# A change to a kernel

A Trainium2 kernel in Tile for eight cores. Each change is traced through the code before it is run; then its result is given, and at the end why.

## The inputs

From the reference program:

~~~python
kernel_name = 'mk_hybrid_d1_jaxref_r4_97bbbd'
~~~

The reference program's inputs, by name, type and shape, before any split over the cores:

~~~text
L0_attn_a_x: bfloat16 [4, 1024, 256]
L0_attn_a_w_qkv: bfloat16 [256, 768]
L0_attn_a_b_qkv: bfloat16 [768]
L0_attn_a_w_out: bfloat16 [256, 256]
L0_attn_a_b_out: bfloat16 [256]
L0_attn_b_log_dt: bfloat16 [256]
L0_attn_b_A_real_log: bfloat16 [256, 64]
L0_attn_b_A_imag: bfloat16 [256, 64]
L0_attn_b_C_real: bfloat16 [256, 64]
L0_attn_b_C_imag: bfloat16 [256, 64]
L0_attn_b_D: bfloat16 [256]
L0_attn_b_W_out: bfloat16 [256, 512]
L0_attn_b_b_out: bfloat16 [512]
L0_ffn_w_gate: bfloat16 [704, 256]
L0_ffn_w_up: bfloat16 [704, 256]
L0_ffn_w_down: bfloat16 [256, 704]
~~~

## The kernel

This version passes the check below. Parts that the changes do not touch are left out, as marked.

~~~python
import math
import concourse.bass as bass
import concourse.tile as tile
from concourse import mybir
F32 = mybir.dt.float32
BF = mybir.dt.bfloat16
I16 = mybir.dt.int16
I32 = mybir.dt.int32
A = mybir.AluOpType
ACT = mybir.ActivationFunctionType
AX = mybir.AxisListType
GROUPS = [list(range(8))]
NEG = -1.0e30
TWO_PI = 6.2831845
def input_shard_spec():
    return {"L0_ffn_w_down": (("core_a", "core_b", "hbm"), None)}
class K:
    pass
def quant(nc, pool, src, P, nb, tag, eng, split=1):
    am = pool.tile([P, nb], F32, name=tag + "_am", tag=tag + "_am")
    nc.vector.tensor_reduce(am[:], src.rearrange("p j b -> p b j"), axis=AX.X, op=A.max, apply_absolute_value=True)
    yield
    sb = pool.tile([P, nb], BF, name=tag + "_sb", tag=tag + "_sb")
    nc.vector.tensor_scalar(sb[:], am[:], 1.0 / 6.0, 1e-12, A.mult, A.max)
    yield
    rb = pool.tile([P, nb], BF, name=tag + "_rb", tag=tag + "_rb")
    nc.vector.reciprocal(rb[:], sb[:])
    yield
    xn = pool.tile([P, 16, nb], BF, name=tag + "_xn", tag=tag + "_xn")
    eng[0].tensor_tensor(xn[:], src, rb[:].unsqueeze(1).to_broadcast([P, 16, nb]), A.mult)
    yield
    c = pool.tile([P, 16, nb], BF, name=tag + "_c", tag=tag + "_c")
    nc.vector.tensor_scalar(c[:].bitcast(I16), xn[:].bitcast(I16), 0x7F80, None, A.bitwise_and)
    yield
    nc.vector.tensor_scalar(c[:], c[:], 1.0, 96.0, A.max, A.mult)
    yield
    t = pool.tile([P, 16, nb], BF, name=tag + "_t", tag=tag + "_t")
    eng[1].tensor_tensor(t[:], xn[:], c[:], A.add)
    yield
    eng[2].tensor_tensor(xn[:], t[:], c[:], A.subtract)
    yield
    if split > 1:
        n = nb // split
        o = pool.tile([P, split, 16, n], BF, name=tag + "_o", tag=tag + "_o")
        eng[3].tensor_tensor(o[:].rearrange("p i j b -> p j i b"), xn[:].rearrange("p j (i b) -> p j i b", i=split), sb[:].rearrange("p (i b) -> p i b", i=split).unsqueeze(1).to_broadcast([P, 16, split, n]), A.mult)
        yield
        return o
    eng[3].tensor_tensor(t[:], xn[:], sb[:].unsqueeze(1).to_broadcast([P, 16, nb]), A.mult)
    yield
    return t
def rsqrt_dve(nc, pool, y, v, P, n, tag):
    nc.vector.tensor_scalar(y.bitcast(I32), v.bitcast(I32), -0.5, 1597463007.0, A.mult, A.add)
    t = pool.tile([P, n], F32, name=tag + "_nt", tag=tag + "_nt")
    for _ in range(3):
        nc.vector.tensor_tensor(t[:], y, y, A.mult)
        nc.vector.tensor_tensor(t[:], t[:], v, A.mult)
        nc.vector.tensor_scalar(t[:], t[:], -0.5, 1.5, A.mult, A.add)
        nc.vector.tensor_tensor(y, y, t[:], A.mult)
def weave(*gens):
    gens = list(gens)
    while gens:
        for g in list(gens):
            if next(g, g) is g:
                gens.remove(g)
            else:
                yield
def drain(g):
    while True:
        try:
            next(g)
        except StopIteration as e:
            return e.value
def moments(nc, k, pool, src, tag):
    st = pool.tile([128, 6], F32, name=tag + "_st", tag=tag + "_st")
    nc.vector.bn_stats(st[:], src)
    yield
    mv = pool.tile([128, 2], F32, name=tag + "_mv", tag=tag + "_mv", bufs=4)
    nc.vector.bn_aggr(mv[:], st[:])
    yield
    ve = pool.tile([128, 1], F32, name=tag + "_ve", tag=tag + "_ve")
    nc.vector.tensor_scalar(ve[:], mv[:, 1:2], 1e-5, None, A.add)
    yield
    rs = pool.tile([128, 1], F32, name=tag + "_rs", tag=tag + "_rs", bufs=4)
    nc.gpsimd.tensor_tensor(rs[:], ve[:], k.mhalf[:], A.pow)
    return mv, rs
def normalise(nc, pool, src, out, mv, rs, tag):
    nb = pool.tile([128, 1], F32, name=tag + "_nb", tag=tag + "_nb")
    nc.vector.scalar_tensor_tensor(nb[:], mv[:, 0:1], -1.0, rs[:], A.mult, A.mult)
    nc.scalar.activation(out, src, ACT.Identity, bias=nb[:], scale=rs[:])
class Ffn:
    def __init__(self, nc, k, wk, xs, tanh, add, tail):
        self.nc, self.k, self.wk, self.xs, self.tanh, self.add, self.tail = nc, k, wk, xs, tanh, add, tail
        self.mv, self.rs, self.xl, self.q, self.qT, self.h, self.hq, self.hqt, self.o = ({} for _ in range(9))
    def ln1(self, c):
        if c > 3:
            return
        self.mv[c], self.rs[c] = yield from moments(self.nc, self.k, self.wk, self.xs[c], "ln")
    def ln2(self, c):
        if c > 3:
            return
        self.xl[c] = self.wk.tile([128, 16, 16], BF, name="xl", tag="xl")
        normalise(self.nc, self.wk, self.xs[c], self.xl[c][:].rearrange("p j b -> p b j"), self.mv.pop(c), self.rs.pop(c), "ln")
    def qx(self, c):
        if c > 3:
            return
        V = self.nc.vector
        self.q[c] = yield from quant(self.nc, self.wk, self.xl.pop(c)[:], 128, 16, "qx", (V, V, V, V))
    def b1(self, c):
        if c > 3:
            return
        nc, k, wk = self.nc, self.k, self.wk
        q = self.q.pop(c)
        trp = k.ps.tile([128, 2, 128], BF, name="trp", tag="tr")
        for kc in range(2):
            nc.tensor.transpose(trp[:, kc, :], q[:].rearrange("p j b -> p (j b)")[:, kc * 128:(kc + 1) * 128], k.ident[:])
        self.qT[c] = wk.tile([128, 2, 128], BF, name="qT", tag="qT")
        nc.scalar.copy(self.qT[c][:], trp[:])
    def b2(self, c, half):
        if c > 3:
            return
        nc, k, wk = self.nc, self.k, self.wk
        G = nc.gpsimd
        qT = self.qT[c]
        if half == 0:
            self.h[c] = wk.tile([128, 16, 44], BF, name="h", tag="h")
        hf = self.h[c][:].rearrange("p j b -> p (j b)")
        sl = slice(half * 352, half * 352 + 352)
        g = k.ps.tile([128, 512], F32, name="g", tag="gu")
        u = k.ps.tile([128, 512], F32, name="u", tag="gu")
        nc.tensor.matmul(g[:, :352], qT[:, 0, :], k.wrec[:, half * 4:half * 4 + 4, 0:88], start=True, stop=False, skip_group_check=True)
        for i, o in enumerate((g, u)):
            for kc in range(2):
                a0 = (kc * 2 + i) * 88
                nc.tensor.matmul(o[:, :352], qT[:, kc, :], k.wrec[:, half * 4:half * 4 + 4, a0:a0 + 88], start=kc == 0, stop=kc == 1)
        us = wk.tile([128, 352], BF, name="usb", tag="usb", bufs=4)
        if self.tanh:
            th = wk.tile([128, 352], F32, name="thf", tag="thf", bufs=2)
            nc.scalar.activation(th[:], g[:, :352], ACT.Tanh, scale=0.5)
            nc.scalar.activation(us[:], u[:, :352], ACT.Copy, scale=0.5)
            sg = wk.tile([128, 352], BF, name="sgf", tag="gsb", bufs=2)
            nc.vector.scalar_tensor_tensor(sg[:], th[:], 1.0, g[:, :352], A.add, A.mult)
        else:
            sg = wk.tile([128, 352], BF, name="sg", tag="gsb", bufs=2)
            nc.scalar.activation(sg[:], g[:, :352], ACT.Silu)
            nc.scalar.copy(us[:], u[:, :352])
        G.tensor_tensor(hf[:, sl], sg[:], us[:], A.mult)
    def c(self, c):
        V, G = self.nc.vector, self.nc.gpsimd
        self.qT.pop(c)
        self.hqt[c] = yield from quant(self.nc, self.wk, self.h.pop(c)[:], 128, 44, "qh", (V, V, V, G))
    def d1(self, c):
        nc, k, wk = self.nc, self.k, self.wk
        hqf = self.hqt.pop(c)[:].rearrange("p j b -> p (j b)")
        trh = k.ps.tile([128, 6, 128], BF, name="trh", tag="trh")
        for i in range(6):
            w = 128 if i < 5 else 64
            nc.tensor.transpose(trh[:w, i, :], hqf[:, i * 128:i * 128 + w], k.ident[:])
        hT = wk.tile([128, 6, 128], BF, name="hT", tag="hT")
        nc.scalar.copy(hT[:, :5, :], trh[:, :5, :])
        nc.scalar.copy(hT[:64, 5, :], trh[:64, 5, :])
        self.o[c] = o = k.ps.tile([128, 256], F32, name="o", tag="o")
        for i in range(6):
            w = 128 if i < 5 else 64
            nc.tensor.matmul(o[:], hT[:w, i, :], k.drec[:w, :, i * 32:i * 32 + 32], start=i == 0, stop=i == 5)
    def e1(self, c):
        if c >= 0:
            yield from self.add(c, self.o.pop(c))
    def e2(self, c):
        if c >= 0:
            self.tail(c)
    def head(self, c):
        self.b1(c)
        self.b2(c, 0)
        self.b2(c, 1)
    def loop(self):
        for c in range(4):
            self.ln2(c + 2)
            h = self.c(c)
            l, x = self.ln1(c + 3), self.qx(c + 2)
            for _ in range(4):
                next(h)
                next(l, None)
            drain(l)
            self.head(c + 1)
            for _ in range(4):
                next(h)
                next(x, None)
            drain(h)
            drain(weave(self.e1(c - 1), x))
            self.e2(c - 1)
            self.d1(c)
        drain(self.e1(3))
        self.e2(3)
def s4_load(nc, k, ins, pw, pid):
    k.ld = pw.tile([32, 1], BF, name="ld")
    k.raw = pw.tile([32, 4, 64], BF, name="raw")
    k.drow = k.pk.tile([1, 32], BF, name="drow")
    q = nc.sync
    for kk in range(2):
        rows = bass.ds(pid * 16 + 128 * kk, 16)
        ps_ = slice(16 * kk, 16 * kk + 16)
        q.dma_start(k.ld[ps_, :], ins["L0_attn_b_log_dt"][rows].unsqueeze(1))
        q.dma_start(k.drow[:, ps_], ins["L0_attn_b_D"][rows].unsqueeze(0))
        for i, n in enumerate(("A_real_log", "A_imag", "C_real", "C_imag")):
            q.dma_start(k.raw[ps_, i, :], ins["L0_attn_b_" + n][rows, :])
def s4_prep_exp(nc, k, pw):
    k.dt = pw.tile([32, 1], F32, name="dt")
    nc.scalar.activation(k.dt[:], k.ld[:], ACT.Exp)
    k.ar = pw.tile([32, 64], F32, name="ar")
    nc.scalar.activation(k.ar[:], k.raw[:, 0, :], ACT.Exp)
def s4_prep(nc, k, pw):
    raw, dt, ar = k.raw, k.dt, k.ar
    D = nc.vector
    ai = pw.tile([32, 64], F32, name="ai")
    ex = pw.tile([32, 2, 64], F32, name="ex")
    k.mag = mag = pw.tile([32, 2, 64], F32, name="mag")
    k.ph = ph = pw.tile([32, 4, 64], F32, name="ph")
    tmp = pw.tile([32, 4, 64], F32, name="tmp")
    MG = 12582912.0
    k.inv = pw.tile([32, 64], F32, name="inv")
    sq = pw.tile([32, 64], F32, name="sq")
    D.tensor_copy(ai[:], raw[:, 1, :])
    D.tensor_scalar(ar[:], ar[:], -1.0, None, A.mult)
    D.tensor_scalar(ph[:, 0, :], ai[:], dt[:], 1.0 / (2 * math.pi), A.mult, A.mult)
    D.tensor_scalar(ex[:, 0, :], ar[:], dt[:], None, A.mult)
    D.tensor_scalar(tmp[:, 0, :], ph[:, 0, :], MG, -MG, A.add, A.add)
    D.tensor_scalar(ex[:, 1, :], ex[:, 0, :], 32.0, None, A.mult)
    D.tensor_tensor(ph[:, 0, :], ph[:, 0, :], tmp[:, 0, :], A.subtract)
    nc.scalar.activation(mag[:], ex[:], ACT.Exp)
    D.tensor_tensor(k.inv[:], ar[:], ar[:], A.mult)
    D.tensor_scalar(ph[:, 2, :], ph[:, 0, :], 32.0, None, A.mult)
    D.tensor_scalar(ph[:, 1, :], ph[:, 0, :], 0.25, None, A.add)
    D.tensor_tensor(sq[:], ai[:], ai[:], A.mult)
    D.tensor_scalar(ph[:, 3, :], ph[:, 2, :], 0.25, None, A.add)
    D.tensor_scalar(tmp[:, 1:3, :], ph[:, 1:3, :], MG, -MG, A.add, A.add)
    D.tensor_tensor(sq[:], sq[:], k.inv[:], A.add)
    D.tensor_scalar(tmp[:, 3, :], ph[:, 3, :], MG, -MG, A.add, A.add)
    D.tensor_tensor(ph[:, 1:4, :], ph[:, 1:4, :], tmp[:, 1:4, :], A.subtract)
    D.tensor_scalar(sq[:], sq[:], 0.5, None, A.mult)
    D.reciprocal(k.inv[:], sq[:])
    k.sn = pw.tile([32, 4, 64], F32, name="sn")
    k.sv = (ar, ai, mag, k.sn)
def s4_prep1(nc, k, pw):
    V = nc.gpsimd
    raw = k.raw
    ar, ai, mag, sn = k.sv
    S = pw.tile([32, 4, 128], F32, name="S")
    er = pw.tile([32, 2, 64], F32, name="er")
    V.tensor_tensor(er[:, 0, :], mag[:, 0, :], sn[:, 1, :], A.mult)
    V.tensor_tensor(er[:, 1, :], mag[:, 0, :], sn[:, 0, :], A.mult)
    em = pw.tile([32, 64], F32, name="em")
    V.tensor_scalar(em[:], er[:, 0, :], -1.0, None, A.add)
    T = [pw.tile([32, 64], F32, name=f"ct{i}") for i in range(6)]
    def cmul(o_r, o_i, xr, xi, yr, yi, conj):
        V.tensor_tensor(T[0][:], xr, yr, A.mult)
        V.tensor_tensor(T[1][:], xi, yi, A.mult)
        V.tensor_tensor(o_r, T[0][:], T[1][:], A.add if conj else A.subtract)
        V.tensor_tensor(T[0][:], xi, yr, A.mult)
        V.tensor_tensor(T[1][:], xr, yi, A.mult)
        V.tensor_tensor(o_i, T[0][:], T[1][:], A.subtract if conj else A.add)
    cmul(T[2][:], T[3][:], raw[:, 2, :], raw[:, 3, :], em[:], er[:, 1, :], False)
    cmul(T[4][:], T[5][:], T[2][:], T[3][:], ar[:], ai[:], True)
    V.tensor_tensor(S[:, 2, 64:128], T[4][:], k.inv[:], A.mult)
    V.tensor_tensor(S[:, 3, 64:128], T[5][:], k.inv[:], A.mult)
# ... lines 265 to 270 left out
    k.S = S
def s4_prep2(nc, k, pw, ps):
    D, V, S, drow = nc.vector, nc.gpsimd, k.S, k.drow
    tp = ps.tile([128, 4, 32], F32, name="tp", tag="prep")
    for i in range(4):
        nc.tensor.transpose(tp[:, i, :], S[:, i, :], k.identf[:])
    w = pw.tile([128, 2, 32], F32, name="w")
    D.tensor_copy(w[:], tp[:, 0:2, :])
    yield
    TR = pw.tile([128, 32, 32], F32, name="TR")
    TI = pw.tile([128, 32, 32], F32, name="TI")
    D.tensor_copy(TR[:, 31, :], tp[:, 2, :])
    yield
    D.tensor_copy(TI[:, 31, :], tp[:, 3, :])
    yield
    t1 = [pw.tile([128, 16, 32], F32, name=f"t1{i}") for i in range(2)]
    t2 = [pw.tile([128, 16, 32], F32, name=f"t2{i}") for i in range(2)]
    cur = w
    for s in range(5):
        m = 1 << s
        if s < 4:
            nw = pw.tile([128, 2, 32], F32, name=f"w{s}")
            a = pw.tile([128, 2, 32], F32, name=f"wa{s}")
            D.tensor_tensor(a[:], cur[:], cur[:], A.mult)
            yield
            D.tensor_tensor(nw[:, 0, :], a[:, 0, :], a[:, 1, :], A.subtract)
            yield
            D.scalar_tensor_tensor(nw[:, 1, :], cur[:, 0, :], 2.0, cur[:, 1, :], A.mult, A.mult)
            yield
        wr = cur[:, 0, :].unsqueeze(1).to_broadcast([128, m, 32])
        wi = cur[:, 1, :].unsqueeze(1).to_broadcast([128, m, 32])
        src, dst = slice(32 - m, 32), slice(32 - 2 * m, 32 - m)
        for i, (T, a1, a2, op) in enumerate(((TR, wr, wi, A.subtract), (TI, wi, wr, A.add))):
            e = D if s == 4 and i == 0 else V
            e.tensor_tensor(t1[i][:, :m, :], TR[:, src, :], a1, A.mult)
            yield
            e.tensor_tensor(t2[i][:, :m, :], TI[:, src, :], a2, A.mult)
            yield
            e.tensor_tensor(T[:, dst, :], t1[i][:, :m, :], t2[i][:, :m, :], op)
            yield
        if s < 4:
            cur = nw
    TB = k.pk.tile([128, 2, 32, 32], BF, name="TB")
    nc.scalar.copy(TB[:, 0], TR[:])
    yield
    V.tensor_copy(TB[:, 1], TI[:])
    yield
    PB = k.pk.tile([64, 2, 32, 32], BF, name="PB")
    nc.sync.dma_start(PB[:], TB[64:128])
    k.TB, k.PB, k.drow = TB, PB, drow
def s4_kernel(nc, k, pw, ps):
    D = nc.vector
    TB, PB, drow = k.TB, k.PB, k.drow
    kd = k.kd
    zz = pw.tile([32, 128], BF, name="zz")
    D.memset(zz[:], 0.0)
    nc.sync.dma_start(kd[:, 1024:1152], zz[:])
    dz = pw.tile([1, 32, 32], BF, name="dz")
    D.memset(dz[:], 0.0)
    D.tensor_copy(dz[:, :, 31], drow[:])
    e31 = pw.tile([1, 32], BF, name="e31")
    D.memset(e31[:], 0.0)
    D.memset(e31[:, 31:32], 1.0)
    ksb = pw.tile([32, 32, 32], BF, name="ksb")
    for hh in range(2):
        kp = ps.tile([32, 16, 32], F32, name="kp", tag="o")
        hs = slice(hh * 16, hh * 16 + 16)
        for j in range(16):
            h = hh * 16 + j
            for ri in range(2):
                nc.tensor.matmul(kp[:, j, :], PB[:, ri, :, h], TB[0:64, ri, :, h], start=j == 0 and ri == 0, stop=False, skip_group_check=True)
        nc.tensor.matmul(kp[:], e31[:], dz[:, hs, :], start=False, stop=True, skip_group_check=True)
        nc.scalar.copy(ksb[:, hs, :], kp[:])
        nc.sync.dma_start(kd[hs, 0:1024].rearrange("h (a b) -> a h b", a=32), ksb[:, hs, :])
    base = kd[:, :]
    for q in range(8):
        src = bass.AP(base.tensor, base.offset + q * 4 * 1152, [[1, 128], [1152, 4], [1, 1024]])
        nc.sync.dma_start(k.G[:, q * 4:q * 4 + 4, :], src)
def ffn_weights(nc, k, pw, wgu, wd):
    D, g = nc.vector, nc.gpsimd
    wp = pw.tile([88, 16, 32], BF, name="wp")
    D.tensor_copy(wp[:].rearrange("p j (i b) -> p i j b", i=2), wgu[:].rearrange("p i (b j) -> p i j b", j=16))
    yield
    k.qw = yield from quant(nc, pw, wp[:], 88, 32, "qw", (D, D, D, D), split=2)
def ffn_weights_d(nc, k, pw, wgu, wd):
    D, g = nc.vector, nc.gpsimd
    wdp = pw.tile([32, 16, 44], BF, name="wdp")
    D.tensor_copy(wdp[:], wd[:].rearrange("p (b j) -> p j b", j=16))
    yield
    k.qd = yield from quant(nc, pw, wdp[:], 32, 44, "qd", (D, D, D, D))
    k.dsend = pw.tile([128, 6, 32], BF, name="dsend")
    g.memset(k.dsend[:], 0.0)
    yield
def ffn_weights_send(nc, tc, k, pw, ps):
    wsend, dsend = pw.tile([128, 2, 2, 88], BF, name="wsend"), k.dsend
    tp = ps.tile([128, 4, 128], BF, name="wtp", tag="prep")
    for i in range(2):
        for kc in range(2):
            nc.tensor.transpose(tp[:, kc * 2 + i, :88], k.qw[:, i].rearrange("p j b -> p (j b)")[:, kc * 128:kc * 128 + 128], k.ident[:88, :88])
    nc.scalar.copy(wsend[:].rearrange("p a b c -> p (a b) c"), tp[:, :, :88])
    qf = k.qd[:].rearrange("p j b -> p (j b)")
    tp = ps.tile([128, 6, 32], BF, name="dtp", tag="prep")
    for i in range(6):
        w = 128 if i < 5 else 64
        nc.tensor.transpose(tp[:w, i, :], qf[:, i * 128:i * 128 + w], k.ident[:32, :32])
    nc.scalar.copy(dsend[:, 0:5, :], tp[:, 0:5, :])
    nc.scalar.copy(dsend[:64, 5, :], tp[:64, 5, :])
    wrec, drec = k.wrec, k.drec
    cm = tc.collective(replica_groups=GROUPS, shared_outs=[wrec[:], drec[:]], sems=2)
    cc = cm.__enter__()
    cc.remote_dma_broadcast_einops(wrec[:], wsend[:].rearrange("p a b c -> p (a b c)"), remote_sem=cc.sems[0], repeat="R p f -> S p R f")
    cc.remote_dma_broadcast_einops(drec[:], dsend[:].rearrange("p a b -> p (a b)"), remote_sem=cc.sems[1], repeat="R p f -> S p R f")
    def arrive():
        cc.wait_inc(cc.sems[0], 16, acquire=[wrec[:]])
        cc.wait_inc(cc.sems[1], 16, acquire=[drec[:]])
        cm.__exit__(None, None, None)
    return arrive
def attention_front(nc, k, at, ps, xb, xh, w, prep):
    D, g = nc.vector, nc.gpsimd
    ident = k.ident
    mv = at.tile([128, 5, 2], F32, name="l1mv")
    D.memset(mv[:, 4, :], 1.0)
    for c in range(5):
        P = 128 if c < 4 else 64
        st = at.tile([128, 6], F32, name="l1st", tag="l1st", bufs=5)
        D.bn_stats(st[:P, :], xb[:, c, :] if c < 4 else xh[:])
        D.bn_aggr(mv[:P, c, :], st[:P, :])
    ve = at.tile([128, 5], F32, name="l1ve")
    rs = at.tile([128, 5], F32, name="l1rs")
    D.tensor_scalar(ve[:], mv[:, :, 1], 1e-5, None, A.add)
    g.tensor_tensor(rs[:], ve[:], k.mhalf[:].to_broadcast([128, 5]), A.pow)
    xnT = at.tile([128, 2, 576], BF, name="xnT")
    s4_prep_exp(nc, k, k.pw)
    for c in range(5):
        P = 128 if c < 4 else 64
        xn = at.tile([128, 256], BF, name="xn", tag="xn", bufs=5)
        D.tensor_scalar(xn[:P, :], xb[:, c, :] if c < 4 else xh[:], mv[:P, c, 0:1], rs[:P, c:c + 1], A.subtract, A.mult)
        tp = ps.tile([128, 2, 128], BF, name="xtp", tag="big")
        for kc in range(2):
            nc.tensor.transpose(tp[:, kc, :P], xn[:P, kc * 128:kc * 128 + 128], ident[:P, :P])
        if c < 4:
            nc.scalar.copy(xnT[:, :, 32 + c * 128:160 + c * 128], tp[:])
        else:
            nc.scalar.copy(xnT[:, :, 0:32], tp[:, :, 0:32])
            nc.scalar.copy(xnT[:, :, 544:576], tp[:, :, 32:64])
    s4_prep(nc, k, k.pw)
    QT = at.tile([128, 2, 512], BF, name="QT")
    KT = at.tile([128, 2, 576], BF, name="KT")
    k.KT, k.xnT, k.QT = KT, xnT, QT
    for gi in range(2):
        qp = ps.tile([128, 512], F32, name="qp", tag="big")
        for kc in range(2):
            nc.tensor.matmul(qp[:], w.qkv[:, kc, gi * 128:gi * 128 + 128], xnT[:, kc, 32:544], start=kc == 0, stop=kc == 1)
        nc.scalar.activation(QT[:, gi, :], qp[:], ACT.Identity, bias=w.bqk[:, gi:gi + 1])
        for hf in range(2):
            kp = ps.tile([128, 512], F32, name="kp2", tag="big")
            for kc in range(2):
                nc.tensor.matmul(kp[:, :288], w.qkv[:, kc, 256 + gi * 128:384 + gi * 128], xnT[:, kc, hf * 288:hf * 288 + 288], start=kc == 0, stop=kc == 1)
            D.tensor_scalar(KT[:, gi, hf * 288:hf * 288 + 288], kp[:, :288], w.bqk[:, 2 + gi:3 + gi], None, A.add)
        drain(query_blocks(nc, k, gi, 0))
    nc.scalar.activation(k.sn[:], k.ph[:], ACT.Sin, scale=TWO_PI)
    nc.scalar.activation(k.junk[:], k.ident[0:1, 0:1], ACT.Exp)
def query_blocks(nc, k, gi, half):
    b = slice(half * 8, half * 8 + 8)
    src = k.QT[:, gi, half * 256:half * 256 + 256].rearrange("p (b q) -> p b q", q=32)
    for h in range(8):
        o = k.Qbd[:, gi, b, h, :]
        if h >= 6:
            nc.scalar.activation(o, src, ACT.Copy, scale=k.hsel[:, h:h + 1])
        else:
            nc.vector.tensor_scalar(o, src, k.hsel[:, h:h + 1], None, A.mult)
            yield
class Attention:
    def __init__(self, nc, k, at, ps, xb, w):
        self.nc, self.k, self.at, self.ps, self.xb, self.w = nc, k, at, ps, xb, w
        self.nm, self.ov, self.pt, self.on, self.oT = {}, {}, {}, {}, {}
    def value(self, b):
        nc, k, w = self.nc, self.k, self.w
        vp = self.ps.tile([128, 256], F32, name="vp", tag="big")
        for kc in range(2):
            nc.tensor.matmul(vp[:], k.xnT[:, kc, b * 64:b * 64 + 128], w.qkv[:, kc, 512:768], start=kc == 0, stop=kc == 1)
        nc.scalar.copy(k.Vt[b][:, :, 0:16], vp[:].rearrange("p (h d) -> p h d", d=16))
    def bias(self):
        nc, w = self.nc, self.w
        bp = self.ps.tile([1, 256], F32, name="bp", tag="o")
        for kc in range(2):
            nc.tensor.matmul(bp[:], w.bv[:, kc:kc + 1], w.wo[:, kc, :], start=kc == 0, stop=kc == 1)
        nc.vector.tensor_tensor(w.bo[:], w.bo[:], bp[:], A.add)
    def peak(self, c, bb):
        if c > 3:
            return
        nc, k, Qbd, KT = self.nc, self.k, self.k.Qbd, self.k.KT
        if bb == 0:
            self.nm[c] = self.at.tile([128, 16], BF, name="nm", tag="nm", bufs=2)
        sp = self.ps.tile([128, 512], F32, name="sp", tag="big")
        t0 = c * 128 + bb * 32
        for j in range(4):
            gi, hh = j // 2, j % 2
            nc.tensor.matmul(sp[:, j * 96:j * 96 + 96], Qbd[:, gi, c * 4 + bb, hh * 4:hh * 4 + 4, :].rearrange("p h q -> p (h q)"), KT[:, gi, t0:t0 + 96], start=j == 0, stop=False, skip_group_check=True)
        edge = k.eF if (c, bb) == (0, 0) else (k.eL if (c, bb) == (3, 3) else None)
        if edge is not None:
            nc.tensor.matmul(sp[:, :384], k.ones1, edge[:].unsqueeze(1).to_broadcast([1, 4, 96]), start=False, stop=False, skip_group_check=True)
        nc.tensor.matmul(sp[:, :384], k.ident[:], k.mk[:].unsqueeze(1).to_broadcast([128, 4, 96]), start=False, stop=True, skip_group_check=True)
        nc.vector.tensor_reduce(self.nm[c][:, bb * 4:bb * 4 + 4], sp[:, :384].rearrange("p (h k) -> p h k", h=4), axis=AX.X, op=A.max, negate=True)
    def turn(self, c):
        if c > 3:
            return
        nc, k = self.nc, self.k
        tpm = self.ps.tile([128, 128], BF, name="tpm", tag="tr")
        nc.tensor.transpose(tpm[32:48, :], self.nm.pop(c)[:], k.ident[:])
        nc.scalar.copy(k.RM[c % 2][32:48, :], tpm[32:48, :])
    def scores(self, c, i):
# ... lines 483 to 485 left out
        st = self.ps.tile([128, 512], F32, name="st", tag="big")
# ... lines 487 to 494 left out
        pt = self.at.tile([128, 8, 2, 32], BF, name="pt", tag="pt", bufs=4)
        nc.scalar.activation(pt[:].rearrange("p h b q -> p b h q"), st[:].rearrange("p (b h q) -> p b h q", b=2, h=8), ACT.Exp, scale=0.25)
        self.pt[c, i] = pt
    def mix(self, c, i):
        nc, k = self.nc, self.k
        if i == 0:
            self.ov[c] = self.ps.tile([128, 16, 17], F32, name="ov", tag="ov")
        bb, gi = i // 2, i % 2
        pt = self.pt.pop((c, i))
        for h in range(8):
            nc.tensor.matmul(self.ov[c][bb * 64:bb * 64 + 64, gi * 8 + h, :], pt[:, h].rearrange("p b q -> p (b q)"), k.Vt[2 * c + bb][:, gi * 8 + h, :], start=True, stop=True, skip_group_check=True)
    def norm(self, c):
        nc = self.nc
        ov = self.ov.pop(c)
        rc = self.at.tile([128, 16], F32, name="rc", tag="rc", bufs=2)
        nc.vector.reciprocal(rc[:], ov[:, :, 16])
        self.on[c] = self.at.tile([128, 16, 16], BF, name="on", tag="on", bufs=2)
        nc.vector.tensor_tensor(self.on[c][:], ov[:, :, 0:16], rc[:].unsqueeze(2).to_broadcast([128, 16, 16]), A.mult)
    def out1(self, c):
        if c < 0:
            return
        nc, k = self.nc, self.k
        on = self.on.pop(c)
        tp = self.ps.tile([128, 2, 128], BF, name="otp", tag="tr")
        for kc in range(2):
            nc.tensor.transpose(tp[:, kc, :], on[:].rearrange("p h d -> p (h d)")[:, kc * 128:kc * 128 + 128], k.ident[:])
        self.oT[c] = self.at.tile([128, 2, 128], BF, name="oT", tag="oT", bufs=2)
        nc.scalar.copy(self.oT[c][:], tp[:])
    def out2(self, c):
        if c < 0:
            return
        nc, k, w = self.nc, self.k, self.w
        oT = self.oT.pop(c)
        op = self.ps.tile([128, 256], F32, name="op", tag="o")
        for kc in range(2):
            nc.tensor.matmul(op[:], oT[:, kc, :], w.wo[:, kc, :], start=kc == 0, stop=False)
        nc.tensor.matmul(op[:], k.ones1, w.bo[:], start=False, stop=True)
        nc.vector.tensor_tensor(k.x[:, c, :], op[:], self.xb[:, c, :], A.add)
    def chunk(self, c, slot):
        self.scores(c, 0)
        self.scores(c, 1)
        self.peak(c + 1, 0)
        slot(0)
        self.mix(c, 0)
        self.peak(c + 1, 1)
        slot(1)
        self.scores(c, 2)
        self.mix(c, 1)
        self.peak(c + 1, 2)
        slot(2)
        self.scores(c, 3)
        self.peak(c + 1, 3)
        slot(3)
        self.mix(c, 2)
        self.out1(c - 1)
        self.turn(c + 1)
        if c < 3:
            self.value(2 * c + 2)
            self.value(2 * c + 3)
        self.mix(c, 3)
        self.norm(c)
        self.out2(c - 1)
        slot(4)
def kernel(tc, ins, outs):
# ... lines 559 to 563 left out
    k.kd = nc.dram_tensor("kd", [32, 1152], BF)
# ... lines 565 to 567 left out
    with (
        tc.tile_pool(name="cp", bufs=1) as cp,
        tc.tile_pool(name="at", bufs=1) as at,
        tc.tile_pool(name="pk", bufs=1) as pk,
        nc.allow_low_precision("bf16 kernel"),
        nc.allow_non_contiguous_dma(reason="small tables"),
    ):
        BUFS = {"big": 3, "tr": 1, "ov": 2, "o": 1, "prep": 1}
        BUFS2 = {"gu": 4, "tr": 1, "trh": 1, "o": 2}
        class Banks:
            def __init__(self, pool, bufs):
                self.pool, self.bufs = pool, bufs
            def tile(self, shape, dt, name, tag):
                return self.pool.tile(shape, dt, name=name, tag=tag, bufs=self.bufs[tag])
        psa_cm = tc.tile_pool(name="psa", bufs=1, space=bass.MemoryType.PSUM)
        ps = Banks(psa_cm.__enter__(), BUFS)
        k.ps = ps
        w = K()
        pw_cm = tc.tile_pool(name="pw", bufs=1)
        pw = pw_cm.__enter__()
        k.pk = pk
        xb = cp.tile([128, 4, 256], BF, name="xb")
        xv = xf[bass.ds(pid * 512, 512), :].rearrange("(c p) d -> p c d", p=128)
        nc.sync.dma_start(xb[:], xv)
        xh = at.tile([64, 256], BF, name="xh")
        nc.sync.dma_start(xh[0:32, :], xf[bass.ds(((pid + 7) % 8) * 512 + 480, 32), :])
        nc.sync.dma_start(xh[32:64, :], xf[bass.ds(((pid + 1) % 8) * 512, 32), :])
        w.qkv = at.tile([128, 2, 768], BF, name="wqkv")
        nc.scalar.dma_start(w.qkv[:], ins["L0_attn_a_w_qkv"].rearrange("(k p) n -> p k n", p=128))
        w.bqk = at.tile([128, 4], BF, name="bqk")
        nc.scalar.dma_start(w.bqk[:], ins["L0_attn_a_b_qkv"][0:512].rearrange("(c p) -> p c", p=128))
        w.bv = at.tile([128, 2], BF, name="bv")
        nc.scalar.dma_start(w.bv[:], ins["L0_attn_a_b_qkv"][512:768].rearrange("(c p) -> p c", p=128))
        s4_load(nc, k, ins, pw, pid)
        wgu = pw.tile([88, 2, 256], BF, name="wgu")
# ... lines 603 to 606 left out
        wd = pw.tile([32, 704], BF, name="wd")
        nc.sync.dma_start(wd[:], ins["L0_ffn_w_down"][:, :])
        w.wo = at.tile([128, 2, 256], BF, name="wo")
        nc.scalar.dma_start(w.wo[:], ins["L0_attn_a_w_out"].rearrange("(k p) n -> p k n", p=128))
        w.bo = at.tile([1, 256], BF, name="bo")
        nc.scalar.dma_start(w.bo[:], ins["L0_attn_a_b_out"][:].unsqueeze(0))
        ws4 = cp.tile([128, 2, 512], BF, name="ws4")
        nc.scalar.dma_start(ws4[:], ins["L0_attn_b_W_out"].rearrange("(k p) n -> p k n", p=128))
        b4 = cp.tile([1, 512], BF, name="b4")
        nc.scalar.dma_start(b4[:], ins["L0_attn_b_b_out"][:].unsqueeze(0))
        k.Qbd = at.tile([128, 2, 16, 8, 32], BF, name="Qbd", tag="Qbd")
        k.hsel = at.tile([128, 8], F32, name="hsel")
# ... lines 619 to 621 left out
        k.junk = cp.tile([1, 1], F32, name="junk")
        k.mhalf = cp.tile([128, 1], F32, name="mhalf")
        g.memset(k.mhalf[:], -0.5)
        k.ident = cp.tile([128, 128], BF, name="ident")
        g.memset(k.ident[:], 0.0)
        g.affine_select(out=k.ident[:], in_=k.ident[:], compare_op=A.not_equal, fill=1.0, base=0, pattern=[[-1, 128]], channel_multiplier=1)
        k.ones512 = cp.tile([1, 512], BF, name="ones512")
        g.memset(k.ones512[:], 1.0)
        k.ones1 = k.ones512[:, 0:128].unsqueeze(2).rearrange("p a b -> p (a b)")
        k.Vt = [at.tile([128, 16, 17], BF, name=f"V{i}") for i in range(8)]
        for t_ in k.Vt:
            g.memset(t_[:, :, 16:17], 1.0)
        par = vpid % 2
        def masks():
            k.mk = at.tile([128, 96], BF, name="mk")
            g.memset(k.mk[:], 0.0)
            for p0 in range(0, 128, 32):
                v = k.mk[p0:p0 + 32, :]
                g.affine_select(out=v, in_=v, compare_op=A.is_ge, fill=NEG, base=0, pattern=[[1, 96]], channel_multiplier=-1)
                g.affine_select(out=v, in_=v, compare_op=A.is_ge, fill=NEG, base=64, pattern=[[-1, 96]], channel_multiplier=1)
            e2 = at.tile([1, 2, 2, 96], BF, name="e2")
            g.memset(e2[:], 0.0)
            g.memset(e2[:, 0, 0, 0:32], NEG)
            g.memset(e2[:, 1, 1, 64:96], NEG)
            k.eF = at.tile([1, 96], BF, name="eF")
            k.eL = at.tile([1, 96], BF, name="eL")
            g.tensor_copy(k.eF[:], e2[:, 0, bass.ds(par, 1), :].rearrange("p o f -> p (o f)"))
            g.tensor_copy(k.eL[:], e2[:, 1, bass.ds(par, 1), :].rearrange("p o f -> p (o f)"))
            g.tensor_copy(k.kF[:, 0:32], k.eF[:, 0:32])
            g.tensor_copy(k.kL[:, 96:128], k.eL[:, 64:96])
            m32 = at.tile([32, 2, 128], BF, name="m32")
            g.memset(m32[:], 0.0)
            for i in range(2):
                g.affine_select(out=m32[:, i], in_=m32[:, i], compare_op=A.is_ge, fill=NEG, base=-32 * i, pattern=[[1, 128]], channel_multiplier=-1)
                g.affine_select(out=m32[:, i], in_=m32[:, i], compare_op=A.is_ge, fill=NEG, base=64 + 32 * i, pattern=[[-1, 128]], channel_multiplier=1)
            g.memset(k.EM[32:64].bitcast(F32), 0.0)
            k.m32 = m32
        def masks_late():
            nc.scalar.copy(k.EM[32:48], k.ident[32:48, 32:48].unsqueeze(2).to_broadcast([16, 16, 128]))
            for t_ in k.RM:
                nc.vector.tensor_copy(t_[0:32, :].rearrange("p (h q) -> p h q", h=4), k.ident[0:32, 0:32].unsqueeze(1).to_broadcast([32, 4, 32]))
            for i in range(2):
                nc.vector.tensor_copy(k.EM[0:32, i * 8:i * 8 + 8].rearrange("p (b g) k -> p b g k", b=2), k.m32[:].unsqueeze(2).to_broadcast([32, 2, 4, 128]))
        k.identf = cp.tile([32, 32], F32, name="identf")
        g.tensor_copy(k.identf[:], k.ident[:32, :32])
        flip = cp.tile([128, 128], BF, name="flip")
        g.memset(flip[:], 0.0)
        g.affine_select(out=flip[:], in_=flip[:], compare_op=A.not_equal, fill=1.0, base=-127, pattern=[[1, 128]], channel_multiplier=1)
        k.x = cp.tile([128, 4, 256], F32, name="x")
        x = [k.x[:, c, :] for c in range(4)]
        k.wrec = cp.tile([128, 8, 4 * 88], BF, name="wrec")
        k.drec = cp.tile([128, 8, 192], BF, name="drec")
        warm = at.tile([128, 512], BF, name="warm")
        k.pw = pw
        k.kF = at.tile([1, 128], BF, name="kF")
        k.kL = at.tile([1, 128], BF, name="kL")
        k.EM = at.tile([128, 16, 128], BF, name="EM")
        k.RM = [at.tile([128, 128], BF, name=f"RM{i}") for i in range(2)]
        e_ = mybir.EngineType
        manual = tc.manual_schedule(engines={e_.PE, e_.Activation, e_.DVE})
        manual.__enter__()
        nc.vector.memset(warm[:].bitcast(F32), 0.0)
        nc.vector.memset(k.kF[:], 0.0)
        nc.vector.memset(k.kL[:], 0.0)
        for t_ in k.RM:
            nc.vector.memset(t_[:].bitcast(F32), 0.0)
        nc.vector.memset(k.EM[64:128].bitcast(F32), 0.0)
        wps = ps.tile([128, 512], F32, name="wps", tag="big")
        for i in range(25):
            nc.tensor.matmul(wps[:], warm[:, 0:128], warm[:], start=True, stop=True, skip_group_check=True)
        attention_front(nc, k, at, ps, xb, xh, w, None)
        masks()
        inner = tc.manual_schedule(engines={e_.Pool})
        inner.__enter__()
        t = Attention(nc, k, at, ps, xb, w)
        for bb in range(4):
            t.peak(0, bb)
        masks_late()
        t.value(0)
        t.turn(0)
        t.value(1)
        s4_prep1(nc, k, pw)
        qb = weave(query_blocks(nc, k, 0, 1), query_blocks(nc, k, 1, 1))
        p2 = s4_prep2(nc, k, pw, ps)
        pf = weave(ffn_weights(nc, k, pw, wgu, wd), ffn_weights_d(nc, k, pw, wgu, wd))
        def take(g, n):
            for _ in range(n):
                if next(g, g) is g:
                    break
        def slot0(i):
            take(qb, 4)
            if i == 4:
                drain(qb)
                take(pf, 4)
        t.chunk(0, slot0)
        t.bias()
        def slot1(i):
            take(pf, (2, 2, 0, 4, 4)[i])
            if i == 1:
                take(p2, 6)
            if i == 3:
                take(p2, 9)
            if i == 4:
                take(p2, 9)
        t.chunk(1, slot1)
        def slot2(i):
            if i == 0:
                drain(pf)
                take(p2, 6)
            elif i == 1:
                take(p2, 3)
            elif i == 3:
                drain(p2)
                k.arrive = ffn_weights_send(nc, tc, k, pw, ps)
        t.chunk(2, slot2)
        k.arrive()
        pw_cm.__exit__(None, None, None)
        with (
            tc.tile_pool(name="gp", bufs=1, reuse_waits="tile") as gp,
            tc.tile_pool(name="wk", bufs=2, reuse_waits="tile") as wk,
        ):
            k.G = gp.tile([128, 32, 1024], BF, name="G")
            us = cp.tile([128, 8, 4, 32], BF, name="us")
            m3 = {}
            def add1(c, o):
                nc.vector.tensor_tensor(x[c], o[:], x[c], A.add)
                yield
                m3[c] = yield from moments(nc, k, wk, x[c].rearrange("p (k s i) -> p s k i", k=2, s=8), "ln3")
            def tail1(c):
                normalise(nc, wk, x[c].rearrange("p (k s i) -> p s k i", k=2, s=8), us[:, :, c, :].rearrange("p s (k i) -> p s k i", k=2), *m3.pop(c), "ln3")
            f = Ffn(nc, k, wk, x, False, add1, tail1)
            def slot3(i):
                if i == 0:
                    drain(f.ln1(0))
                elif i == 1:
                    drain(f.ln1(1))
                    f.ln2(0)
                elif i == 3:
                    f.ln2(1)
                    drain(weave(f.qx(0), f.qx(1)))
            t.chunk(3, slot3)
            psa_cm.__exit__(None, None, None)
            psb_cm = tc.tile_pool(name="psb", bufs=1, space=bass.MemoryType.PSUM, reuse_waits="tile")
            k.ps = ps = t.ps = Banks(psb_cm.__enter__(), BUFS2)
            f.b1(0)
            f.b2(0, 0)
            t.out1(3)
            f.b2(0, 1)
            t.out2(3)
            drain(f.ln1(2))
            s4_kernel(nc, k, pk, ps)
            f.loop()
            ur = cp.tile([128, 8, 128], BF, name="ur")
            with tc.collective(replica_groups=GROUPS, shared_outs=[ur[:]], sems=1) as cc:
# ... lines 776 to 779 left out
            ys = [cp.tile([128, 8, 4, 16], BF, name=f"ys{i}") for i in range(2)]
            yrs = [cp.tile([128, 8, 64], BF, name=f"yr{i}") for i in range(2)]
            for hh in range(2):
                yp = ps.tile([128, 16, 4, 8], F32, name="yp", tag="gu")
                for j in range(16):
                    h = hh * 16 + j
                    for d in range(8):
                        nc.tensor.matmul(yp[:, j, :, d:8], k.G[:, h, 896 - d * 128:1024 - d * 128], uv[:, :, 0:8 - d, h], start=d == 0, stop=d == 7, skip_group_check=True)
                nc.scalar.activation(ys[hh][:].rearrange("p (b w) c h -> p h b (w c)", w=2), yp[:], ACT.Gelu_apprx_tanh)
                with tc.collective(replica_groups=GROUPS, shared_outs=[yrs[hh][:]], sems=1) as cc:
                    cc.remote_dma_broadcast_einops(yrs[hh][:], ys[hh][:].rearrange("p s c h -> p s (c h)"), remote_sem=cc.sems[0], rearrange="R p S f -> S p R f")
                    cc.wait_inc(cc.sems[0], 16, acquire=[yrs[hh][:]])
            yc = [cp.tile([128, 4, 8, 16], BF, name=f"yc{i}") for i in range(2)]
            for hh in range(2):
                nc.vector.tensor_copy(yc[hh][:], yrs[hh][:].rearrange("p s (c h) -> p c s h", c=4))
            def glu(c):
                yT = wk.tile([128, 2, 128], BF, name="yT", tag="yT")
                zp = ps.tile([128, 512], F32, name="zp", tag="gu")
                for hh in range(2):
                    tp = ps.tile([128, 128], BF, name="ytp", tag="tr" if hh else "trh")
                    nc.tensor.transpose(tp[:], yc[hh][:, c].rearrange("p s h -> p (s h)"), flip[:])
                    nc.scalar.copy(yT[:, hh, :], tp[:])
                    nc.tensor.matmul(zp[:], yT[:, hh, :], ws4[:, hh, :], start=hh == 0, stop=False)
                nc.tensor.matmul(zp[:], k.ones1, b4[:], start=False, stop=True)
                th = wk.tile([128, 256], F32, name="th", tag="th")
                nc.scalar.activation(th[:], zp[:, 256:512], ACT.Tanh, scale=0.5)
                t1 = wk.tile([128, 256], F32, name="t1g", tag="t1g")
                nc.vector.scalar_tensor_tensor(t1[:], th[:], 1.0, zp[:, 0:256], A.add, A.mult)
                nc.vector.scalar_tensor_tensor(x[c], t1[:], 0.5, x[c], A.mult, A.add)
            fs = cp.tile([128, 4, 256], BF, name="fs")
            ev = at.tile([128, 4, 8, 256], BF, name="ev", tag="Qbd")
            every = [ev[:, i] for i in range(4)]
            with tc.collective(replica_groups=GROUPS, shared_outs=every, sems=4) as cc:
                def arrive(c):
                    if c >= 0:
                        cc.wait_inc(cc.sems[c], 16, acquire=[every[c]])
                        nc.sync.dma_start(out[:, :].rearrange("(r c p) d -> c p r d", c=4, p=128)[c], every[c])
                def add2(c, o):
                    nc.vector.tensor_tensor(fs[:, c, :], o[:], x[c], A.add)
                    yield
                    cc.remote_dma_broadcast_einops(every[c], fs[:, c, :], remote_sem=cc.sems[c], repeat="R p f -> S p R f")
                def tail2(c):
                    arrive(c - 1)
                f = Ffn(nc, k, wk, x, True, add2, tail2)
                glu(0)
                drain(f.ln1(0))
                glu(1)
                f.ln2(0)
                drain(weave(f.qx(0), f.ln1(1)))
                f.ln2(1)
                f.head(0)
                glu(2)
                drain(weave(f.qx(1), f.ln1(2)))
                glu(3)
                f.loop()
                arrive(3)
            inner.__exit__(None, None, None)
            manual.__exit__(None, None, None)
            psb_cm.__exit__(None, None, None)
~~~

## The check

Each version is built for the chip and then run in the instruction-level simulator with its race detector on. The run must end, and the outputs must be finite and agree with the reference within bounds. A version can fail by a data race, a semaphore race, a deadlock, NaN or inf, wrong values, a read of memory that it has not written, or a refusal by the build. The simulator fills memory that was never written with NaN and refuses most reads of bytes that still belong to an earlier tile. Tile gives a tile its slot at its first write; tiles of one tag take their slots in the order in which the code first writes them, while other ready work may be reordered; a deadlock over slots is found when the kernel is built.

## Change 1, to the kernel above

~~~diff
--- before.py
+++ after.py
@@ -90,7 +90,7 @@
 class Ffn:
     def __init__(self, nc, k, wk, xs, tanh, add, tail):
         self.nc, self.k, self.wk, self.xs, self.tanh, self.add, self.tail = nc, k, wk, xs, tanh, add, tail
-        self.mv, self.rs, self.xl, self.q, self.qT, self.h, self.hq, self.hqt, self.o = ({} for _ in range(9))
+        self.mv, self.rs, self.xl, self.q, self.qT, self.h, self.hq, self.hqt, self.o, self.hT = ({} for _ in range(10))
     def ln1(self, c):
         if c > 3:
             return
@@ -149,6 +149,8 @@
         self.qT.pop(c)
         self.hqt[c] = yield from quant(self.nc, self.wk, self.h.pop(c)[:], 128, 44, "qh", (V, V, V, G))
     def d1(self, c):
+        if c < 0:
+            return
         nc, k, wk = self.nc, self.k, self.wk
         hqf = self.hqt.pop(c)[:].rearrange("p j b -> p (j b)")
         trh = k.ps.tile([128, 6, 128], BF, name="trh", tag="trh")
@@ -158,6 +160,12 @@
         hT = wk.tile([128, 6, 128], BF, name="hT", tag="hT")
         nc.scalar.copy(hT[:, :5, :], trh[:, :5, :])
         nc.scalar.copy(hT[:64, 5, :], trh[:64, 5, :])
+        self.hT[c] = hT
+    def d2(self, c):
+        if c < 0:
+            return
+        nc, k, wk = self.nc, self.k, self.wk
+        hT = self.hT.pop(c)
         self.o[c] = o = k.ps.tile([128, 256], F32, name="o", tag="o")
         for i in range(6):
             w = 128 if i < 5 else 64
@@ -168,27 +176,28 @@
     def e2(self, c):
         if c >= 0:
             self.tail(c)
-    def head(self, c):
-        self.b1(c)
-        self.b2(c, 0)
-        self.b2(c, 1)
     def loop(self):
         for c in range(4):
             self.ln2(c + 2)
-            h = self.c(c)
-            l, x = self.ln1(c + 3), self.qx(c + 2)
+            self.e2(c - 2)
+            h, l, x = self.c(c), self.ln1(c + 3), self.qx(c + 2)
             for _ in range(4):
                 next(h)
                 next(l, None)
             drain(l)
-            self.head(c + 1)
+            self.b2(c + 1, 0)
+            self.d1(c - 1)
+            self.b2(c + 1, 1)
+            self.d2(c - 1)
             for _ in range(4):
                 next(h)
                 next(x, None)
             drain(h)
             drain(weave(self.e1(c - 1), x))
-            self.e2(c - 1)
-            self.d1(c)
+            self.b1(c + 2)
+        self.e2(2)
+        self.d1(3)
+        self.d2(3)
         drain(self.e1(3))
         self.e2(3)
 def s4_load(nc, k, ins, pw, pid):
@@ -271,7 +280,7 @@
     k.S = S
 def s4_prep2(nc, k, pw, ps):
     D, V, S, drow = nc.vector, nc.gpsimd, k.S, k.drow
-    tp = ps.tile([128, 4, 32], F32, name="tp", tag="prep")
+    tp = ps.tile([128, 4, 32], F32, name="tp", tag="o")
     for i in range(4):
         nc.tensor.transpose(tp[:, i, :], S[:, i, :], k.identf[:])
     w = pw.tile([128, 2, 32], F32, name="w")
@@ -285,31 +294,34 @@
     yield
     t1 = [pw.tile([128, 16, 32], F32, name=f"t1{i}") for i in range(2)]
     t2 = [pw.tile([128, 16, 32], F32, name=f"t2{i}") for i in range(2)]
-    cur = w
+    ws = [w]
+    for s in range(4):
+        cur = ws[s]
+        nw = pw.tile([128, 2, 32], F32, name=f"w{s}")
+        a = pw.tile([128, 2, 32], F32, name=f"wa{s}")
+        D.tensor_tensor(a[:], cur[:], cur[:], A.mult)
+        yield
+        D.scalar_tensor_tensor(nw[:, 1, :], cur[:, 0, :], 2.0, cur[:, 1, :], A.mult, A.mult)
+        yield
+        D.tensor_tensor(nw[:, 0, :], a[:, 0, :], a[:, 1, :], A.subtract)
+        yield
+        ws.append(nw)
     for s in range(5):
         m = 1 << s
-        if s < 4:
-            nw = pw.tile([128, 2, 32], F32, name=f"w{s}")
-            a = pw.tile([128, 2, 32], F32, name=f"wa{s}")
-            D.tensor_tensor(a[:], cur[:], cur[:], A.mult)
-            yield
-            D.tensor_tensor(nw[:, 0, :], a[:, 0, :], a[:, 1, :], A.subtract)
-            yield
-            D.scalar_tensor_tensor(nw[:, 1, :], cur[:, 0, :], 2.0, cur[:, 1, :], A.mult, A.mult)
-            yield
-        wr = cur[:, 0, :].unsqueeze(1).to_broadcast([128, m, 32])
-        wi = cur[:, 1, :].unsqueeze(1).to_broadcast([128, m, 32])
+        wr = ws[s][:, 0, :].unsqueeze(1).to_broadcast([128, m, 32])
+        wi = ws[s][:, 1, :].unsqueeze(1).to_broadcast([128, m, 32])
         src, dst = slice(32 - m, 32), slice(32 - 2 * m, 32 - m)
         for i, (T, a1, a2, op) in enumerate(((TR, wr, wi, A.subtract), (TI, wi, wr, A.add))):
-            e = D if s == 4 and i == 0 else V
+            e = D if s >= 3 and i == 0 else V
             e.tensor_tensor(t1[i][:, :m, :], TR[:, src, :], a1, A.mult)
-            yield
+            if e is D:
+                yield
             e.tensor_tensor(t2[i][:, :m, :], TI[:, src, :], a2, A.mult)
-            yield
+            if e is D:
+                yield
             e.tensor_tensor(T[:, dst, :], t1[i][:, :m, :], t2[i][:, :m, :], op)
-            yield
-        if s < 4:
-            cur = nw
+            if e is D:
+                yield
     TB = k.pk.tile([128, 2, 32, 32], BF, name="TB")
     nc.scalar.copy(TB[:, 0], TR[:])
     yield
@@ -363,13 +375,13 @@
     yield
 def ffn_weights_send(nc, tc, k, pw, ps):
     wsend, dsend = pw.tile([128, 2, 2, 88], BF, name="wsend"), k.dsend
-    tp = ps.tile([128, 4, 128], BF, name="wtp", tag="prep")
+    tp = ps.tile([128, 4, 128], BF, name="wtp", tag="o")
     for i in range(2):
         for kc in range(2):
             nc.tensor.transpose(tp[:, kc * 2 + i, :88], k.qw[:, i].rearrange("p j b -> p (j b)")[:, kc * 128:kc * 128 + 128], k.ident[:88, :88])
     nc.scalar.copy(wsend[:].rearrange("p a b c -> p (a b) c"), tp[:, :, :88])
     qf = k.qd[:].rearrange("p j b -> p (j b)")
-    tp = ps.tile([128, 6, 32], BF, name="dtp", tag="prep")
+    tp = ps.tile([128, 6, 32], BF, name="dtp", tag="o")
     for i in range(6):
         w = 128 if i < 5 else 64
         nc.tensor.transpose(tp[:w, i, :], qf[:, i * 128:i * 128 + w], k.ident[:32, :32])
@@ -414,6 +426,7 @@
             nc.scalar.copy(xnT[:, :, 0:32], tp[:, :, 0:32])
             nc.scalar.copy(xnT[:, :, 544:576], tp[:, :, 32:64])
     s4_prep(nc, k, k.pw)
+    k.spin(2)
     QT = at.tile([128, 2, 512], BF, name="QT")
     KT = at.tile([128, 2, 576], BF, name="KT")
     k.KT, k.xnT, k.QT = KT, xnT, QT
@@ -427,6 +440,7 @@
             for kc in range(2):
                 nc.tensor.matmul(kp[:, :288], w.qkv[:, kc, 256 + gi * 128:384 + gi * 128], xnT[:, kc, hf * 288:hf * 288 + 288], start=kc == 0, stop=kc == 1)
             D.tensor_scalar(KT[:, gi, hf * 288:hf * 288 + 288], kp[:, :288], w.bqk[:, 2 + gi:3 + gi], None, A.add)
+        k.spin(4)
         drain(query_blocks(nc, k, gi, 0))
     nc.scalar.activation(k.sn[:], k.ph[:], ACT.Sin, scale=TWO_PI)
     nc.scalar.activation(k.junk[:], k.ident[0:1, 0:1], ACT.Exp)
@@ -572,7 +586,7 @@
         nc.allow_low_precision("bf16 kernel"),
         nc.allow_non_contiguous_dma(reason="small tables"),
     ):
-        BUFS = {"big": 3, "tr": 1, "ov": 2, "o": 1, "prep": 1}
+        BUFS = {"big": 4, "tr": 1, "ov": 2, "o": 1}
         BUFS2 = {"gu": 4, "tr": 1, "trh": 1, "o": 2}
         class Banks:
             def __init__(self, pool, bufs):
@@ -657,7 +671,7 @@
             g.memset(k.EM[32:64].bitcast(F32), 0.0)
             k.m32 = m32
         def masks_late():
-            nc.scalar.copy(k.EM[32:48], k.ident[32:48, 32:48].unsqueeze(2).to_broadcast([16, 16, 128]))
+            nc.vector.tensor_copy(k.EM[32:48], k.ident[32:48, 32:48].unsqueeze(2).to_broadcast([16, 16, 128]))
             for t_ in k.RM:
                 nc.vector.tensor_copy(t_[0:32, :].rearrange("p (h q) -> p h q", h=4), k.ident[0:32, 0:32].unsqueeze(1).to_broadcast([32, 4, 32]))
             for i in range(2):
@@ -686,17 +700,20 @@
         for t_ in k.RM:
             nc.vector.memset(t_[:].bitcast(F32), 0.0)
         nc.vector.memset(k.EM[64:128].bitcast(F32), 0.0)
-        wps = ps.tile([128, 512], F32, name="wps", tag="big")
-        for i in range(25):
-            nc.tensor.matmul(wps[:], warm[:, 0:128], warm[:], start=True, stop=True, skip_group_check=True)
+        wps = ps.tile([128, 512], F32, name="wps", tag="o")
+        def spin(n):
+            for i in range(n):
+                nc.tensor.matmul(wps[:], warm[:, 0:128], warm[:], start=True, stop=True, skip_group_check=True)
+        k.spin = spin
+        spin(25)
         attention_front(nc, k, at, ps, xb, xh, w, None)
         masks()
         inner = tc.manual_schedule(engines={e_.Pool})
         inner.__enter__()
         t = Attention(nc, k, at, ps, xb, w)
+        masks_late()
         for bb in range(4):
             t.peak(0, bb)
-        masks_late()
         t.value(0)
         t.turn(0)
         t.value(1)
@@ -709,32 +726,26 @@
                 if next(g, g) is g:
                     break
         def slot0(i):
-            take(qb, 4)
+            take(qb, (3, 3, 0, 2, 4)[i])
             if i == 4:
                 drain(qb)
-                take(pf, 4)
+                take(p2, 6)
+                take(pf, 2)
         t.chunk(0, slot0)
         t.bias()
         def slot1(i):
-            take(pf, (2, 2, 0, 4, 4)[i])
-            if i == 1:
-                take(p2, 6)
-            if i == 3:
-                take(p2, 9)
-            if i == 4:
-                take(p2, 9)
+            take(weave(p2, pf), (3, 3, 0, 5, 5)[i])
         t.chunk(1, slot1)
         def slot2(i):
-            if i == 0:
+            if i < 2:
+                take(pf, 4)
+            elif i == 2:
                 drain(pf)
-                take(p2, 6)
-            elif i == 1:
-                take(p2, 3)
             elif i == 3:
+                k.arrive = ffn_weights_send(nc, tc, k, pw, ps)
+            else:
                 drain(p2)
-                k.arrive = ffn_weights_send(nc, tc, k, pw, ps)
         t.chunk(2, slot2)
-        k.arrive()
         pw_cm.__exit__(None, None, None)
         with (
             tc.tile_pool(name="gp", bufs=1, reuse_waits="tile") as gp,
@@ -752,24 +763,25 @@
             f = Ffn(nc, k, wk, x, False, add1, tail1)
             def slot3(i):
                 if i == 0:
-                    drain(f.ln1(0))
+                    k.arrive()
+                    drain(weave(f.ln1(0), f.ln1(1)))
                 elif i == 1:
-                    drain(f.ln1(1))
                     f.ln2(0)
+                    f.ln2(1)
                 elif i == 3:
-                    f.ln2(1)
+                    s4_kernel(nc, k, pk, ps)
                     drain(weave(f.qx(0), f.qx(1)))
             t.chunk(3, slot3)
             psa_cm.__exit__(None, None, None)
             psb_cm = tc.tile_pool(name="psb", bufs=1, space=bass.MemoryType.PSUM, reuse_waits="tile")
             k.ps = ps = t.ps = Banks(psb_cm.__enter__(), BUFS2)
             f.b1(0)
+            drain(f.ln1(2))
             f.b2(0, 0)
             t.out1(3)
             f.b2(0, 1)
             t.out2(3)
-            drain(f.ln1(2))
-            s4_kernel(nc, k, pk, ps)
+            f.b1(1)
             f.loop()
             ur = cp.tile([128, 8, 128], BF, name="ur")
             with tc.collective(replica_groups=GROUPS, shared_outs=[ur[:]], sems=1) as cc:
@@ -827,9 +839,12 @@
                 f.ln2(0)
                 drain(weave(f.qx(0), f.ln1(1)))
                 f.ln2(1)
-                f.head(0)
+                f.b1(0)
                 glu(2)
                 drain(weave(f.qx(1), f.ln1(2)))
+                f.b2(0, 0)
+                f.b2(0, 1)
+                f.b1(1)
                 glu(3)
                 f.loop()
                 arrive(3)
~~~

### Trace

1. Hunks in order.
 - `Ffn.__init__`: adds dict `hT`, ten names for ten dicts.
 - `d1`/`d2`: `d1` is split after the `hT` copies; `d2` holds the `o` matmuls. SBUF tag `hT`, PSUM tags `trh` and `o`.
 - `loop`: `head` is removed; `b1`, `d1`, `d2` and `e2` move.
 - `s4_prep2`: `tp` goes to tag `o`; the powers are built first in `ws`; `s >= 3` with `i == 0` goes to DVE; fewer yields.
 - `ffn_weights_send`: `wtp` and `dtp` go to tag `o`.
 - `attention_front`: `k.spin(2)` and `k.spin(4)`.
 - `BUFS`: `big` 4, `prep` gone.
 - `masks_late`: one copy moves to DVE, and the call moves before `peak`.
 - `wps`: tag `o`, written by `spin`.
 - `slot0..slot3`: redistributed; `k.arrive()` moves after the `pw` exit; `s4_kernel` moves into chunk 3.
 - Second `Ffn` prologue: `b1`, `b2`, `b1`.

2. PSUM space. `BUFS` gives 4+1+2+1 = 8 banks, and `BUFS2` is 4+1+1+2 = 8. The tenants of `o` in psa are `wps` 2048 B, `tp` 4*32*4 = 512 B, `bp` 1024 B, `op` 1024 B, `wtp` 4*128*2 = 1024 B, `dtp` 384 B and `kp` 16*32*4 = 2048 B. Each fits a bank. No `tag="prep"` remains among the printed lines, so `self.bufs[tag]` finds its key.

3. Can one slot for `o` in psa lock up? First writes come in this order.
 - `wps`: its last access is the second `k.spin(4)`, at gi = 1, before chunk 0.
 - `tp`: first written by `take(p2, 6)` in `slot0(4)`. Its readers are the copies to `w`, `TR[:, 31]` and `TI[:, 31]`, at yields 1, 2 and 3. All are issued inside that take.
 - `bp`: `t.bias()` comes next and its reader follows directly.
 - `op` of c = 0: in chunk 1, read in the same call.
 - `wtp` then `dtp`: `slot2(3)`; the ACT copy of `wtp` precedes the first `dtp` transpose. Then `op` of c = 1 in the same chunk.
 - Two `kp`: `slot3(3)`, each read by `nc.scalar.copy(ksb[:, hs, :], kp[:])`. Then `op` of c = 2.
 Every tenant's last access is written before the next tenant's first write, so in-order engines form no cycle.

4. `spin` names: `k.spin = spin` precedes `attention_front`. `warm` is memset in full before, by `nc.vector.memset(warm[:].bitcast(F32), 0.0)`. `wps` is written only by TensorE and never read. MATMULs complete in program order, per the Trainium skill's TensorE page, so overwriting the bank repeatedly conflicts with nobody.

5. `s4_prep2` arithmetic. `ws` gets w, then four squarings, so indices 0..4 exist. Each `nw` has both halves written from `cur` and `a` before the next squaring reads it. At s = 0, m = 1, src is 31:32 and dst is 30:31; at s = 3, src is 24:32 and dst 16:24; at s = 4, src is 16:32 and dst 0:16. `TI` reads `TR[:, src]`, which the preceding `TR[:, dst]` write does not touch. At s = 3 DVE reads rows that Pool wrote at s = 2 and reuses `t1[0]`, `t2[0]`; these are tracked tile accesses, and Tile emits the waits. Pool takes only SBUF operands here.

6. Generators. `take(weave(p2, pf), n)` drops a weave after n steps. Does that close `p2`? `weave` calls `next(g, g)` without delegating, so `p2` and `pf` live on through the outer names. Yields of `p2`: 3 + 12 + 3 + 3 + 2 = 23. Taken: 6 in slot0, then 2+2+0+3+3 = 10 in slot1, so 16. `drain(p2)` in `slot2(4)` finishes and sets `k.TB`, `k.PB`. `drain(pf)` in `slot2(2)` sets `k.qw`, `k.qd`, `k.dsend` before the send at `slot2(3)`. An exhausted `pf` would only raise StopIteration, which `drain` catches.

7. Queries. The counts in `slot0` are smaller, but `drain(qb)` at i = 4 completes half 1. `peak(1, bb)` in chunk 0 uses blocks 4..7, all half 0; blocks 8 and up are first used in chunk 1. The middle of `scores` is left out, but it runs on c = 0 in chunk 0.

8. `masks_late` now precedes `peak(0, ...)`. Its sources are `k.ident` and `k.m32`, and `k.m32 = m32` is set in `masks()` called before it. `EM[32:64]` is memset on Pool before the DVE copy into 32:48. Input and output both start at partition 32. BF16, SBUF to SBUF: legal on DVE.

9. `k.arrive()` after `pw_cm.__exit__`. Could `gp` or `wk` overwrite `wsend` while the remote DMA still reads it? Tile's release of a tile depends on all its accessors, the broadcast among them, and both new pools have `reuse_waits="tile"`. The old wait on received counts did not show the end of this core's own sends either, so the protection is the same tracked release. `wk` tiles are first written by `ln1` after `k.arrive()`; `G` only in `slot3(3)`. Readers of `wrec` (`b2`) and `drec` (`d2`) follow `acquire`. The waits need only sends that every core issued in chunk 2, so no core waits on later work. The collective now spans a pool exit and two pool openings; whether the builder objects is not visible in the printed lines.

10. `s4_kernel` early. `k.G`, `k.kd`, `TB`, `PB` and `drow` all exist; `ps` in the closure is still psa, whose `o` was counted in step 3. `kd` writes still precede the overlapping read in the same order.

11. First loop. Before it: `b1(0)`, `ln1(2)`, both halves of `b2(0)`, `b1(1)`. `x[2]` is written by `out2(2)` in chunk 3 and `x[3]` by `out2(3)` before `ln1(3)`.
 - c = 0: `ln2(2)`; `c(0)` pops `qT[0]`; `b2(1, *)` reads `qT[1]`; `d1(-1)` and `d2(-1)` return; `qx(2)`; `b1(2)` takes the `qT` slot of 0, last read by `b2(0, 1)`.
 - c = 1: `ln2(3)`, `b2(2, 0)`, `d1(0)`, `b2(2, 1)`, `d2(0)`; `h[2]` takes the slot of `h[0]`; `e1(0)` pops `o[0]`; `b1(3)`.
 - c = 3: `e2(1)`, `b2(4)` returns before touching `qT`, `d1(2)`, `d2(2)`, `e1(2)`, `b1(5)` returns.
 - After: `e2(2)`, `d1(3)`, `d2(3)`, `e1(3)`, `e2(3)`.
 `m3[c]` is set by `e1(c)` and popped by `e2(c)` one trip later; `ln3_mv` and `ln3_rs` have 4 slots and at most two are alive. `qh_t` has 2 slots: `hqt[0]` is read by `d1(0)` in trip 1, before trip 2 writes the third tile. `o` in psb has 2 and at most one is pending.

12. Slots before the loop. `ln_st` and `ln_ve` have 2 for the woven `ln1(0)`, `ln1(1)`; `xl` has 2 for 0 and 1; xl[2] comes after both were quantised. `qx_t` number 3 follows `b1(0)`.

13. Second `Ffn`. `b1(0)` follows `qx(0)`; `b1(1)` follows `qx(1)`; `glu(3)` precedes `ln1(3)`. `zp` shares `gu` with four slots, each read inside its own call. `e2(1)` waits for `sems[0]`, whose send was issued in `e1(0)` two trips earlier; `e2(3)` takes 2 and `arrive(3)` closes the last.

14. Weighing: no order, slot or name fault was found. The riskiest access is the reuse of `pw` bytes while the broadcast may still read `wsend`, closed by the tracked release. The residue is the open collective across pool boundaries. The forecast is a pass.

Verdict before the run: it passes the check (chance of passing: 80 in 100).

### Result

The version passed the check.

## Why change 1 passed

A near version read memory that it had not written, or went out of bounds:

~~~text
concourse.bass_interp.WorkerFailure: Worker process crashed during simulation: 1 (exit code 1), 2 (exit code 1), 3 (exit code 1), 4 (exit code 1), 5 (exit code 1), 6 (exit code 1), 7 (exit code 1), 8 (exit code 1)
Worker 1 raised RuntimeError: Attempt to read data for sbuf tensor Qbd_154 (id: 20) accessed memory that's partially uninitialized
(The other workers' errors are in this exception's `raised`, and on stderr.)
~~~

From that version to this one:

~~~diff
--- before.py
+++ after.py
@@ -729,4 +729,5 @@
             take(qb, (3, 3, 0, 2, 4)[i])
             if i == 4:
+                drain(qb)
                 take(p2, 6)
                 take(pf, 2)
~~~

The place where the near version broke is the query fill. `query_blocks` yields only for `h` 0 to 5; heads 6 and 7 are written by `nc.scalar.activation(o, src, ACT.Copy, ...)` with no yield after it. Two generators in `qb` give 2 × 6 = 12 yields, and `take(qb, (3, 3, 0, 2, 4)[i])` sums to 12. The twelfth resumption stops just after the last DVE copy, so heads 6 and 7 of half 1, for both `gi`, come only from one further resumption: `drain(qb)`. The five takes of 4 in the earlier kernel made 20 and ran past this point by themselves; with 12 the drain carries the result.

The near version lacks exactly that line, and its message names `Qbd` as "partially uninitialized". The reader is not named. Likely it is `peak(2, 0)` in chunk 1: block `c * 4 + bb` = 8 is half 1, and `hh` = 1 reads heads 4 to 7, of which 6 and 7 are missing.

The rule comes from the code (a generator's tail after its last yield runs only on another `next`) and from the message (here the simulator refused a read of unwritten bytes). With the drain, these writes are issued in chunk 0, before chunk 1 reads them.

On a chip. No chip run of this version is shown, and a pass in the simulator leaves that open.

The trace in hindsight. The forecast was right. Step 7 decided the place: it named `drain(qb)` at i = 4 as what completes half 1, and chunk 1 as the first use of blocks 8 and up. It did not count the 12 yields against the 12 takes, so it missed that the drain alone issues heads 6 and 7. Step 14 ranked the `pw` reuse as riskiest instead; the passing run includes that reuse and reported no fault there. The pass settles step 9's doubt: the builder accepts a collective open across the pool exit and openings. Step 7 left the `scores` lines unseen, and step 9's release argument rests partly on Tile's described behaviour.

To carry over. When a change lowers the number of steps taken from a generator, count its yields against the takes and check that something runs the code after its last yield before the first read.
